# A change to a kernel

A Trainium2 kernel in raw Bass. Each change is traced through the code before it is run; then its result is given, and at the end why.

## The inputs

From the reference program:

~~~python
kernel_name = 'mk_metaformer_d1_conv_nchw512_r4_e4b340'
~~~

The reference program's inputs, by name, type and shape:

~~~text
x: float32 [16, 128, 32, 32]
L0_conv_Wq: float32 [8, 128, 16]
L0_conv_Wk: float32 [8, 128, 16]
L0_conv_Wv: float32 [8, 128, 16]
L0_conv_Wproj: float32 [128, 128]
L0_conv_bproj: float32 [128]
L0_ffn_w_gating: float32 [128, 16]
L0_ffn_w1: float32 [16, 128, 512]
L0_ffn_w2: float32 [16, 512, 128]
~~~

## The kernel

This version passes the check below. Parts that the changes do not touch are left out, as marked.

~~~python
from contextlib import ExitStack
import concourse.bass as bass
from concourse import mybir
FP32 = mybir.dt.float32
F32R = mybir.dt.float32r
BF16 = mybir.dt.bfloat16
I32 = mybir.dt.int32
ALU = mybir.AluOpType
ACT = mybir.ActivationFunctionType
AX = mybir.AxisListType
P = 128
B, C, T = 16, 128, 1024
H, D = 8, 16
HG = 4
G = H // HG
TB = T // P
HALF = T // 2
SCALE = 1.0 / float(D) ** 0.5
LN1_EPS, LN2_EPS = 1e-6, 1e-5
STAGES = G * 2
UNITS = TB * HG
SLOTS = STAGES * UNITS
LEAD = 46
MSLOT = 26
RING = 3
PRING = 16
NORMS = 14
BUSY = (3, 4, 5, 6, 7, 18, 19, 20, 21)
WEIGH_AT = [(0, None)] * UNITS
for _n in range(-1, UNITS // 4 - 1):
    for _part in range(2):
        WEIGH_AT[(4 * _n + 5 if _n else 7) + (1 if _n == 0 else 2) * _part] = (_n, _part)
Q_PART = (0, 0, 1)
K_PART = (0, 1, 0)
STACK = 16 * len(Q_PART)
MPARTS = 2
SIDES = 2
LAYERS = HG // SIDES
SIDE = P // SIDES
MROWS = MPARTS * HG
E = 16
HID = 512
HC = HID // P
CAP = T * 2 * 2 // E
GATE_EPS = 1e-9
REG = B * T + P
ROWW = C + 4
SKIP = 1 << 20
BLOCKS = 2 * B * T // P + E
XR = 8
WR = 4
WLEAD = 2
TAB_STEPS = 15
ROUTE_A, ROUTE_B = 23, 30
def wait(eng, sem, value):
    if isinstance(value, int) and value <= 0:
        return
    eng.wait_ge(sem, value)
def wait_apart(eng, passed, sem, value):
    wait(eng, sem, value)
    if not isinstance(value, int):
        eng.sem_inc(passed, 1)
def ring_free(n):
    return n - RING + 1 if n % SLOTS >= SLOTS % RING else n - SLOTS % RING + 1
def norms_before(b, s):
    return NORMS * b + (-4, 0, 3, 6, 10)[s + 1]
def metaformer(nc, x, wq, wk, wv, wproj, bproj, wgate, w1, w2, out):
    ctx = ExitStack()
    with ctx:
        def sb(name, shape, dt=FP32):
            return ctx.enter_context(nc.sbuf_tensor("sb_" + name, shape, dt))
        def sem(name):
            return ctx.enter_context(nc.semaphore(name))
        x_v = x.rearrange("b c h w -> b c (h w)")
        out_v = out.rearrange("b c h w -> b c (h w)")
        sorted_rows = nc.dram_tensor("sorted_rows", (E * REG + P, ROWW), FP32, kind="Internal").ap()
        expert_out = nc.dram_tensor("expert_out", (2 * B * T, C), FP32, kind="Internal").ap()
        w2_dram = nc.dram_tensor("w2_dram", (E, HID, C), FP32, kind="Internal").ap()
        table_dram = nc.dram_tensor("table_dram", (2, 3 * P), I32, kind="Internal").ap()
        arena_a = sb("arena_a", [P, PRING * HALF])
        probs = arena_a[:, :].rearrange("p (u t) -> p u t", u=PRING)
# ... lines 82 to 86 left out
        stacks_f = arena_b[:, :].bitcast(FP32).rearrange("p (o g l t) -> p o g l t", o=2, g=G, l=LAYERS)
# ... lines 88 to 95 left out
        def cut(n):
            nonlocal at
            at += n
            return arena_c[:, at - n:at]
# ... lines 100 to 113 left out
        v_pad = arena_d[:, :].rearrange("p (j h d) -> p j h d", j=TB, h=H)
# ... lines 115 to 138 left out
        before = counts[:, 0:TB * 3 * E].rearrange("p (j m e) -> p j m e", j=TB, m=3)
# ... lines 140 to 171 left out
        banks = ctx.enter_context(nc.psum_tensor("banks", [P, 8, HALF], FP32))
        ps_score, ps_max = banks[:, 0:RING], banks[:, RING:2 * RING]
        ps_pv, misc = banks[:, 6], banks[:, 7]
# ... lines 175 to 177 left out
        key_rows = sem("key_rows")
# ... lines 179 to 195 left out
        v_placed = sem("v_placed")
# ... lines 197 to 203 left out
        scores_ready = sem("scores_ready")
        exp_done = sem("exp_done")
        pv_done = sem("pv_done")
        norm_steps = sem("norm_steps")
# ... lines 208 to 249 left out
        y_summed = sem("y_summed")
        yt_psum = sem("yt_psum")
        out_ready = sem("out_ready")
        out_stored = [sem(f"out_stored{s}") for s in range(2)]
        gp_passed = sem("gp_passed")
        sp_passed = sem("sp_passed")
        dve_passed = sem("dve_passed")
        SETUP = 19
        SETUP_IDENT = 2
        KEY_ROWS = SIDES
        WEIGHTS = (2 + 1 + H + 1 + 1) * 16
        STACKED = 2 * len(Q_PART) * SIDES * 16
        block = ctx.enter_context(nc.Block())
        @block.sync
        def _(sp):
            def load_x(b):
                wait_apart(sp, sp_passed, xt_psum, 2 * b)
                sp.dma_start(x_in[:, :], x_v[b] if isinstance(b, int) else x_v[bass.ds(b, 1)].rearrange(
                    "a c t -> (a c) t")).then_inc(x_loaded, 16)
            def load_res(b):
                wait_apart(sp, sp_passed, x1_stored, 16 * b)
                wait_apart(sp, sp_passed, lg_psum, b)
                wait_apart(sp, sp_passed, tt_psum, 2 * b)
                sp.dma_start(res[:, :], x_v[b] if isinstance(b, int) else x_v[bass.ds(b, 1)].rearrange(
                    "a c t -> (a c) t")).then_inc(res_loaded, 16)
            def stack(b, g):
                wait_apart(sp, sp_passed, scores_ready, SLOTS * (b - 1) + 2 * UNITS * (g + 1))
                for o, part in ((0, Q_PART), (1, K_PART)):
                    wait_apart(sp, sp_passed, qk_parts, 8 * b + 4 * (o + 1))
                    for r, level in enumerate(part):
                        for s in range(SIDES):
                            to, of = SIDE * s + 16 * r, 64 * g + 32 * s
                            sp.dma_start(stacks_f[to:to + 16, o, g, :, :],
                                         parts[of:of + 32, o, level, :]).then_inc(stacked[g], 16)
            def load_m(b, s):
                g, half = s % STAGES // 2, s % 2
                wait_apart(sp, sp_passed, m_copied, STAGES * b + s + 1)
                for side in range(SIDES):
                    to = SIDE * side + STACK
                    sp.dma_start(stacks_f[to:to + MPARTS, 0, g, :, half * HALF:(half + 1) * HALF],
                                 m_row[MPARTS * LAYERS * side:MPARTS * LAYERS * (side + 1), :]).then_inc(m_loaded, 16)
            def store_x1(b):
                wait_apart(sp, sp_passed, x1_ready, 2 * (b + 1))
                dst = x1_all[:, b, :] if isinstance(b, int) else x1_all[:, bass.ds(b, 1), :].rearrange(
                    "p a t -> p (a t)")
                sp.dma_start(dst, x1[:, :]).then_inc(x1_stored, 16)
            sp.dma_start(x_in[:, :], x_v[0]).then_inc(x_loaded, 16)
            for o, w in ((0, wq), (1, wk)):
# ... lines 298 to 302 left out
                q = 32 * (h % HG) + D * (h // HG)
                sp.dma_start(wp_sb[q:q + D, :], wproj[h * D:(h + 1) * D, :]).then_inc(weights_in, 16)
            sp.dma_start(w2_dram.rearrange("e (c p) d -> (e c) (p d)", p=P),
                         w2.rearrange("e (c p) d -> (e c) (p d)", p=P)).then_inc(w2_copied_out, 16)
            sp.wait_ge(key_rows, KEY_ROWS)
            stack(0, 0)
            load_x(1)
            load_m(0, 0)
            def batch(b, first, last):
                stack(b, 1)
                if not first:
                    store_x1(b - 1)
                load_m(b, 1)
                if not last:
                    wait_apart(sp, sp_passed, xt_psum, 2 * (b + 2))
                    if not (isinstance(b, int) and b + 2 >= B):
                        load_x(b + 2)
                load_m(b, 2)
                if not last:
                    stack(b + 1, 0)
                load_res(b)
                load_m(b, 3)
                if not last:
                    load_m(b, 4)
# ... lines 327 to 330 left out
            batch(B - 1, False, True)
            sp.wait_ge(pv_done, 32 * B)
            sp.wait_ge(scattered, 256 * (B - 1))
            sp.dma_start(w1_all, w1.rearrange("e d h -> d e h")).then_inc(w1_loaded, 16)
# ... lines 335 to 340 left out
            def pad_half(half):
                sp.reg_load(pad_regs, pad_place[0:1, half * E // 2:(half + 1) * E // 2])
                for reg in pad_regs:
                    row = sp.snap(reg, min_val=0, max_val=E * REG)
                    sp.dma_start(sorted_rows[bass.ds(row, P), :], pad_row[:, :]).then_inc(pads_written, 16)
# ... lines 346 to 357 left out
            def load_block(r, s):
                i = XR * r + s
                row = sp.value_load(table[0:1, 1, i:i + 1] if isinstance(i, int) else table[0:1, 1, bass.ds(i, 1)],
                                    min_val=0, max_val=E * REG)
                wait_apart(sp, sp_passed, y_scaled, i - XR + 1)
                wait_apart(sp, sp_passed, dest_copied, i - XR + 1)
                sp.dma_start(blk_in[:, s, :], sorted_rows[bass.ds(row, P), :]).then_inc(blk_loaded[s], 16)
            for s in range(XR):
# ... lines 366 to 371 left out
            def load_y(r, s):
                b = 2 * r + s
                wait_apart(sp, sp_passed, yt_psum, 2 * (b - 1))
                for k in range(2):
                    sp.dma_start(y_in[:, s, k], expert_out[bass.ds(k * B * T + b * T, T), :].rearrange(
                        "(j p) d -> p j d", p=P)).then_inc(y_loaded[s], 16)
            def store_out(r, s):
                b = 2 * r + s
                wait_apart(sp, sp_passed, out_ready, 2 * (b + 1))
                sp.dma_start(out_v[bass.ds(b, 1)].rearrange("a c t -> (a c) t"), o_buf[:, s, :]).then_inc(
                    out_stored[s], 16)
# ... lines 383 to 393 left out
        def _(gp):
            n = 0
            def step(inst):
                nonlocal n
                n += 1
                inst.then_inc(setup, 1)
            def eye(view, pattern, cm, base_, op, fill):
                gp.wait_ge(setup, n)
                step(nc.gpsimd.affine_select(out=view, in_=view, compare_op=op, fill=fill, base=base_,
                                             pattern=pattern, channel_multiplier=cm))
# ... lines 404 to 419 left out
            gp.wait_ge(setup, n)
            for pattern, start, cm, num in (
                ([[0, TB], [-1, E]], E, 0, TB * E), ([[REG, E]], 0, 0, E),
                ([[P, TB], [B * T, 2]], 0, 1, TB * 2), ([[0, 1]], 0, 1, 1), ([[1, 3]], 0, 3, 3),
            ):
                step(nc.gpsimd.iota(iota_i[:, at_i:at_i + num], pattern=pattern, base=start, channel_multiplier=cm))
                at_i += num
            assert n == SETUP, n
            gp.wait_ge(setup, n)
            nc.gpsimd.memset(stacks_f[SIDE + 32:2 * SIDE, 1, :, :, :], 1.0).then_inc(key_rows, 1)
            gp.wait_ge(key_rows, KEY_ROWS)
            def ln_factors(b, which, eps, stats_done, done):
                wait_apart(gp, gp_passed, stats_done, 16 * (b + 1))
                nc.gpsimd.tensor_scalar(ln_var[:, which, :], mean_var[:, which, :, 1], 1.0, eps,
                                        ALU.mult, ALU.add).then_inc(done, 1)
                nc.gpsimd.tensor_scalar(neg_mean[:, which, :], mean_var[:, which, :, 0], -1.0, 0.0,
                                        ALU.mult, ALU.add).then_inc(done, 1)
                wait_apart(gp, gp_passed, done, 3 * b + 2)
                nc.gpsimd.tensor_tensor(out=rstd[:, which, :], in0=ln_var[:, which, :], in1=neg_half[:, :],
                                        op=ALU.pow).then_inc(done, 1)
                wait_apart(gp, gp_passed, done, 3 * b + 3)
            def normalise_x(b):
                ln_factors(b, 0, LN1_EPS, ln1_stats, ln1_scale)
                for j in range(TB):
                    nc.gpsimd.tensor_scalar(xt[:, j, :], xt[:, j, :], neg_mean[:, 0, j:j + 1], rstd[:, 0, j:j + 1],
                                            ALU.add, ALU.mult).then_inc(xt_normed, 1)
            def split_qk(b, i):
                o, half = i // 2, i % 2
                cols = slice(half * HALF, (half + 1) * HALF)
                wait_apart(gp, gp_passed, qk_copied, 4 * b + i + 1)
                nc.gpsimd.tensor_scalar(parts_r[:, o, 0, cols], parts[:, o, 1, cols], 1.0, 0.0, ALU.mult,
                                        ALU.add).then_inc(qk_parts, 1)
                wait_apart(gp, gp_passed, qk_parts, 8 * b + 2 * i + 1)
                nc.gpsimd.tensor_tensor(out=parts_r[:, o, 1, cols], in0=parts[:, o, 1, cols],
                                        in1=parts[:, o, 0, cols], op=ALU.subtract).then_inc(qk_parts, 1)
            def place_v(b, g):
                wait_apart(gp, gp_passed, v_copied, 2 * (b + 1))
                wait_apart(gp, gp_passed, pv_done, 32 * b - 32 + 16 * (g + 1))
                nc.gpsimd.tensor_scalar(v_pad[:, :, HG * g:HG * g + HG, 0:D], v_st[:, :, HG * g:HG * g + HG, :],
                                        1.0, 0.0, ALU.mult, ALU.add).then_inc(v_placed, 1)
            def add_bias(b):
                wait_apart(gp, gp_passed, res_loaded, 16 * (b + 1))
                r3 = res[:, :].rearrange("p (j c) -> p j c", j=TB)
                nc.gpsimd.tensor_tensor(out=r3, in0=r3, in1=bias[:, :].unsqueeze(1).to_broadcast([P, TB, C]),
                                        op=ALU.add).then_inc(res_ready, 1)
            def normalise_tokens(b):
                ln_factors(b, 1, LN2_EPS, ln2_stats, ln2_scale)
                wait_apart(gp, gp_passed, scattered, 256 * b)
                for j in range(TB):
                    nc.gpsimd.tensor_scalar(rows[:, 0, j, 0:C], tok[:, j, :], neg_mean[:, 1, j:j + 1],
                                            rstd[:, 1, j:j + 1], ALU.add, ALU.mult).then_inc(rows_normed, 1)
            def fold(out, tile, op, step, after):
                n, src = E // 2, tile
                while n:
                    dst = folds[:, :, 0:n] if n > 1 else out.unsqueeze(2)
                    step(nc.gpsimd.tensor_tensor(out=dst, in0=src[:, :, 0:n], in1=src[:, :, n:2 * n], op=op))
                    src = folds
                    if n > 1:
                        after()
                    n //= 2
            def place_rows(b):
                count = [0]
                def step(inst):
                    inst.then_inc(route_b, 1)
                    count[0] += 1
                def after():
                    wait_apart(gp, gp_passed, route_b, ROUTE_B * b + count[0])
                def over(t):
                    return t.unsqueeze(1).to_broadcast([P, TB, E])
# ... lines 489 to 532 left out
            def scatter(b, k):
                wait_apart(gp, gp_passed, routed, b + 1)
                wait_apart(gp, gp_passed, rows_copied, 2 * (b + 1))
                for j in range(TB):
                    nc.gpsimd.indirect_dma_start(
                        out=sorted_rows[:, :], out_offset=bass.IndirectOffsetOnAxis(ap=place[:, k, j:j + 1], axis=0),
                        in_=rows[:, k, j, :], in_offset=None).then_inc(scattered, 16)
            gp.wait_ge(weights_in, WEIGHTS)
            normalise_x(0)
            place_v(0, 0)
            def batch(b, first, last):
                place_v(b, 1)
                if not last:
                    normalise_x(b + 1)
                if not last:
                    split_qk(b + 1, 0)
                if not first:
                    normalise_tokens(b - 1)
                if not last:
                    for i in range(1, 4):
                        split_qk(b + 1, i)
                    place_v(b + 1, 0)
                add_bias(b)
                if not first:
                    place_rows(b - 1)
                    scatter(b - 1, 0)
                    scatter(b - 1, 1)
# ... lines 560 to 567 left out
            def scatter_y(r, s):
                wait_apart(gp, gp_passed, y_scaled, XR * r + s + 1)
                wait_apart(gp, gp_passed, dest_copied, XR * r + s + 1)
                nc.gpsimd.indirect_dma_start(
                    out=expert_out[:, :], out_offset=bass.IndirectOffsetOnAxis(ap=blk_dest[:, s % WR:s % WR + 1], axis=0),
                    in_=blk_y[:, s % WR, :], in_offset=None, bounds_check=2 * B * T - 1,
                    oob_is_err=False).then_inc(y_stored[s % WR], 16)
# ... lines 575 to 578 left out
        def _(act):
            def exp_unit(b, u):
                wait(act, scores_ready, SLOTS * b + u + 1)
                if u % 4 == 0:
                    wait(act, pv_done, 32 * b + (u - PRING) // 4 + 1)
                nc.scalar.activation(probs[:, u % PRING, :], ps_score[:, u % RING, :], ACT.Exp,
                                     scale=SCALE).then_inc(exp_done, 1)
            def copy_xt(b, half):
                wait(act, xt_psum, 2 * b + half + 1)
                wait(act, v_psum, 2 * b)
                nc.scalar.activation(xt[:, 4 * half:4 * half + 4, :],
                                     misc[:, :].rearrange("p (j c) -> p j c", j=4), ACT.Copy).then_inc(xt_copied, 1)
            def copy_qk(b, i):
                o, half = i // 2, i % 2
                wait(act, qk_psum, 4 * b + i + 1)
                if i == 0:
                    for g in range(G):
                        wait(act, stacked[g], STACKED * b)
                nc.scalar.activation(parts[:, o, 1, half * HALF:(half + 1) * HALF], misc[:, :],
                                     ACT.Copy).then_inc(qk_copied, 1)
            def copy_v(b, half):
                wait(act, v_psum, 2 * b + half + 1)
                wait(act, v_placed, 2 * b)
                nc.scalar.activation(v_st[:, 4 * half:4 * half + 4, :, :].rearrange("p j h d -> p j (h d)"),
                                     misc[:, :].rearrange("p (j n) -> p j n", j=4), ACT.Copy).then_inc(v_copied, 1)
            def copy_m(b, s):
                k = STAGES * b + s
                wait(act, m_psum, k + 1)
                wait(act, m_loaded, 16 * SIDES * k)
                nc.scalar.activation(m_row[0:MROWS, :], misc[0:MROWS, :], ACT.Copy).then_inc(m_copied, 1)
            def copy_tokens(b, half):
                wait(act, tt_psum, 2 * b + half + 1)
                wait(act, rows_normed, TB * b)
                nc.scalar.activation(tok[:, 4 * half:4 * half + 4, :],
                                     misc[:, :].rearrange("p (j c) -> p j c", j=4), ACT.Copy).then_inc(tok_copied, 1)
            def gate_exponentials(b):
                wait(act, gate_shifted, b + 1)
                nc.scalar.activation(tmp[:, :, :], gat[:, :, :], ACT.Exp).then_inc(gate_exp, 1)
            def copy_rows(b, half):
                wait(act, rows_normed, TB * (b + 1))
                wait(act, scattered, 256 * b)
                js = slice(4 * half, 4 * half + 4)
                nc.scalar.activation(rows[:, 1, js, 0:C], rows[:, 0, js, 0:C], ACT.Copy).then_inc(rows_copied, 1)
            def copy_counts(b):
                wait(act, cs_psum, b + 1)
                wait(act, routed, b)
                nc.scalar.activation(counts[:, :], misc[:, 0:TB * 3 * E + 3 * E], ACT.Copy).then_inc(cs_taken, 1)
# ... lines 626 to 632 left out
            def batch(b, first, last):
                for u in range(SLOTS):
                    exp_unit(b, u)
                    if not last:
                        if u == 2:
                            copy_xt(b + 1, 0)
                        if u == 6:
                            copy_xt(b + 1, 1)
                        if u == 29:
                            copy_qk(b + 1, 0)
                        if u == 42:
                            copy_qk(b + 1, 1)
                        if u == 45:
                            copy_qk(b + 1, 2)
                        if u == 49:
                            copy_qk(b + 1, 3)
                        if u == 52:
                            copy_v(b + 1, 0)
                        if u == 55:
                            copy_v(b + 1, 1)
                    if not first:
                        if u == 23:
                            copy_tokens(b - 1, 0)
                        if u == 25:
                            copy_tokens(b - 1, 1)
                        if u == 41:
                            gate_exponentials(b - 1)
                        if u in (76, 80):
                            copy_rows(b - 1, (u - 76) // 4)
                        if u == 101:
                            copy_counts(b - 1)
                    if u % UNITS == MSLOT + 1 and not (last and u > 96):
                        copy_m(b, u // UNITS + 1)
# ... lines 666 to 675 left out
            def copy_block(r, s):
                i = XR * r + s
                wait(act, blk_tr, i + 1)
                wait(act, hid_psum, i - 1)
                nc.scalar.activation(blk_xt[:, s % 2, :], ps_xt[:, s % 2, 0:P], ACT.Copy).then_inc(blk_tr_copied, 1)
            def block_relu(r, s):
                i = XR * r + s
                wait(act, hid_psum, i + 1)
                wait(act, y_psum, i - 1)
                nc.scalar.activation(hid[:, s % 2, :], ps_h[:, s % 2, :], ACT.Relu).then_inc(hid_done, 1)
# ... lines 686 to 698 left out
        def _(dve):
            def take_max(b, m):
                s, u = m // UNITS, m % UNITS
                side, kh, tl = u % SIDES, u // SIDES % 2, u // (2 * SIDES)
                at = (tl * SIDES + side) * 2 + kh
                wait(dve, max_ready, SLOTS * b + m + 1)
                nc.vector.tensor_reduce(out=m_red[:, s % 2, at:at + 1], in_=ps_max[:, m % SLOTS % RING, :], axis=AX.X,
                                        op=ALU.max).then_inc(max_taken, 1)
            def row_maxima(b, s):
                k = STAGES * b + s
                wait(dve, max_taken, UNITS * (k + 1))
                wait(dve, m_split, 2 * (k - 1))
                nc.vector.tensor_reduce(out=m_neg[:, s % 2, :],
                                        in_=m_red[:, s % 2, :].rearrange("p (n s) -> p n s", s=2),
                                        axis=AX.X, op=ALU.max, negate=True).then_inc(m_ready, 1)
            def split_m(b, s, step):
                k = STAGES * b + s
                neg = m_neg[:, s % 2, :].rearrange("p (l t s) -> p t s l", l=LAYERS, t=HG)
                wait(dve, m_split, 2 * k + step)
                if step == 0:
                    wait(dve, m_ready, k + 1)
                    wait(dve, m_psum, k)
                    nc.vector.tensor_copy(m_parts[:, :, :, 0, :], neg).then_inc(m_split, 1)
                if step == 1:
                    nc.vector.tensor_tensor(out=m_parts[:, :, :, 1, :], in0=neg, in1=m_parts_f[:, :, :, 0, :],
                                            op=ALU.subtract).then_inc(m_split, 1)
            def divide(b, s, step):
                k = STAGES * b + s
                g, half = s % STAGES // 2, s % 2
                wait(dve, norm_steps, norms_before(b, s) + step)
                if step == 0:
                    wait(dve, pv_done, 8 * (k + 1))
                    nc.vector.transpose(o_t[:, :, :].rearrange("p n d -> p (n d)"), ps_pv[:, :]).then_inc(norm_steps, 1)
                if step == 1:
                    nc.vector.reciprocal(o_rec[:, :], o_t[:, :, D]).then_inc(norm_steps, 1)
                if step == 2:
                    nc.vector.tensor_tensor(out=o_n[:, half, :, D * g:D * (g + 1)], in0=o_t[:, :, 0:D],
                                            in1=o_rec[:, :].unsqueeze(2).to_broadcast([P, HALF // 32, D]),
                                            op=ALU.mult).then_inc(norm_steps, 1)
                if step == 3 and g == G - 1:
                    wait(dve, pj_psum, 2 * b if s >= 0 else 2 * (b - 1))
                    nc.vector.transpose(att[:, half * HALF:(half + 1) * HALF],
                                        o_n[:, half, :, :].rearrange("p n d -> p (n d)")).then_inc(norm_steps, 1)
            def norm_stats(b, which, copied, done, j):
                src = xt if which == 0 else tok
                wait(dve, copied, 2 * b + j // 4 + 1)
                nc.vector.bn_stats(stats[:, which, j, :], src[:, j, :]).then_inc(done, 1)
            def norm_means(b, which, done):
                wait_apart(dve, dve_passed, done, 16 * b + TB)
                for j in range(TB):
                    nc.vector.bn_aggr(mean_var[:, which, j, :], stats[:, which, j:j + 1, :]).then_inc(done, 1)
            def add_residual(b, half):
                cols = slice(half * HALF, (half + 1) * HALF)
                wait(dve, pj_psum, 2 * b + half + 1)
                wait(dve, res_ready, b + 1)
                nc.vector.tensor_tensor(out=x1[:, cols], in0=misc[:, :], in1=res[:, cols],
                                        op=ALU.add).then_inc(x1_ready, 1)
            def wide(t, n=E):
                return t.unsqueeze(2).to_broadcast([P, TB, n])
            def choose(b):
                count = [0]
                def step(inst):
                    inst.then_inc(route_a, 1)
                    count[0] += 1
                def after():
                    wait(dve, route_a, ROUTE_A * b + count[0])
# ... lines 765 to 776 left out
                def step(inst):
                    inst.then_inc(route_a, 1)
                    count[0] += 1
                def after():
                    wait(dve, route_a, ROUTE_A * b + count[0])
# ... lines 782 to 833 left out
                yield
                after()
                step(nc.vector.tensor_scalar(small[:, 7, :], small[:, 7, :], GATE_EPS, None, ALU.add))
                yield
                after()
                step(nc.vector.reciprocal(small[:, 7, :], small[:, 7, :]))
                yield
                after()
                assert count[0] == ROUTE_A, count
            nc.vector.memset(stacks_f[32:SIDE, 1, :, :, :], 1.0).then_inc(key_rows, 1)
            for j in range(TB):
                norm_stats(0, 0, xt_copied, ln1_stats, j)
            norm_means(0, 0, ln1_stats)
            dve.wait_ge(setup, SETUP)
            at_i = 0
            for dst, num in ((e_rev[:, :, :].rearrange("p j e -> p (j e)"), TB * E), (reg_base[:, :], E),
                             (dest_f[:, :, :].rearrange("p j k -> p (j k)"), TB * 2), (part_no[:, :], 1),
                             (blk_no[:, :], 3)):
                nc.vector.tensor_copy(dst, iota_i[:, at_i:at_i + num]).then_inc(setup_v, 1)
# ... lines 853 to 855 left out
            for o in range(2):
                for g in range(G):
                    nc.vector.tensor_copy(
                        wq_r[:, o, 64 * g:64 * g + 64].rearrange("c (s d l) -> c s d l", s=SIDES, d=D),
                        wq_in[:, o, HG * g:HG * g + HG, :].rearrange("c (l s) d -> c s d l", s=SIDES)).then_inc(
                        setup_v, 1)
            dve.wait_ge(wg_mean, 1)
            nc.vector.tensor_tensor(out=wg_c[:, :], in0=misc[:, 0:E], in1=wg_sb[:, :],
                                    op=ALU.subtract).then_inc(setup_v, 1)
            dve.wait_ge(setup_v, 11)
            nc.vector.tensor_scalar(wg_c[:, :], wg_c[:, :], -1.0, None, ALU.mult).then_inc(setup_v, 1)
            for i in range(4):
                o, half = i // 2, i % 2
                cols = slice(half * HALF, (half + 1) * HALF)
                dve.wait_ge(qk_copied, i + 1)
                nc.vector.tensor_copy(parts_r[:, o, 0, cols], parts[:, o, 1, cols]).then_inc(qk_parts, 1)
                dve.wait_ge(qk_parts, 2 * i + 1)
                nc.vector.tensor_tensor(out=parts_r[:, o, 1, cols], in0=parts[:, o, 1, cols], in1=parts[:, o, 0, cols],
                                        op=ALU.subtract).then_inc(qk_parts, 1)
            for m in range(LEAD):
# ... lines 876 to 878 left out
                if 0 < m - UNITS < 3:
                    split_m(0, 0, m - UNITS - 1)
            def batch(b, first, last):
                for u in range(SLOTS):
                    m = u + LEAD
                    if not (last and m >= SLOTS):
                        take_max(b, m)
                    if m % UNITS == 0 and not (last and m > SLOTS):
                        row_maxima(b, m // UNITS - 1)
                    if 0 < m % UNITS < 3 and not (last and m > SLOTS + 4):
                        split_m(b, m // UNITS - 1, m % UNITS - 1)
                    if 4 <= u % UNITS < 8 and not (first and u < UNITS):
                        divide(b, u // UNITS - 1, u % UNITS - 4)
                    if not last:
                        if 8 <= u < 16:
                            norm_stats(b + 1, 0, xt_copied, ln1_stats, u - 8)
                        if u == 17:
                            norm_means(b + 1, 0, ln1_stats)
                    if not first:
                        if u == 13:
                            add_residual(b - 1, 0)
                        if u == 17:
                            add_residual(b - 1, 1)
                        if 24 <= u < 32:
                            norm_stats(b - 1, 1, tok_copied, ln2_stats, u - 24)
                        if u == 32:
                            norm_means(b - 1, 1, ln2_stats)
                        if u == 38:
                            choose(b - 1)
                        if u == 44:
                            choice = choose_experts(b - 1)
                        if u >= 44 and u % 2 and u % UNITS not in BUSY:
                            next(choice, None)
# ... lines 912 to 925 left out
            dve.wait_ge(routed, B)
            nc.vector.tensor_scalar(pad_place[:, :], base[:, :], part_no[:, 0:1], None, ALU.add).then_inc(pads_ready, 1)
            tabs = 0
            def tab(inst):
                nonlocal tabs
                tabs += 1
                inst.then_inc(tab_steps, 1)
                dve.wait_ge(tab_steps, tabs)
# ... lines 934 to 937 left out
            def three(t):
                return t.unsqueeze(1).to_broadcast([P, 3, E])
# ... lines 940 to 962 left out
            def experts_of(i):
                dve.reg_load(e_regs, table[0:1, 0, i:i + XR] if isinstance(i, int) else table[0:1, 0, bass.ds(i, XR)])
                return [dve.snap(reg, min_val=0, max_val=E - 1) for reg in e_regs]
            def copy_weights(i, s, e):
                wait(dve, hid_psum, i - WR + 1)
                nc.vector.tensor_copy(w1_blk[:, s % WR, :], w1_all[:, bass.ds(e, 1), :].rearrange(
                    "p a h -> p (a h)")).then_inc(w1_copied, 1)
                wait(dve, y_psum, i - WR + 1)
                nc.vector.tensor_copy(w2_blk[:, s % WR, :], w2_all[:, bass.ds(e, 1), :, :].rearrange(
                    "p a c d -> p (a c d)")).then_inc(w2_copied, 1)
            def scale_y(r, s):
                i = XR * r + s
                wait(dve, y_stored[s % WR], 16 * (XR // WR * r + s // WR))
                wait(dve, blk_loaded[s], 16 * (r + 1))
                nc.vector.tensor_copy(blk_dest[:, s % WR:s % WR + 1], blk_in[:, s, C:C + 1].bitcast(I32)).then_inc(dest_copied, 1)
                wait(dve, y_psum, i + 1)
                nc.vector.tensor_scalar(blk_y[:, s % WR, :], ps_o[:, s % 2, 0:P], blk_in[:, s, C + 1:C + 2], None,
                                        ALU.mult).then_inc(y_scaled, 1)
            def blocks(r, count):
                experts = experts_of(XR * r + WLEAD)
                for s in range(XR):
                    if s < count:
                        copy_weights(XR * r + s + WLEAD, s + WLEAD, experts[s])
                    scale_y(r, s)
# ... lines 987 to 993 left out
            def sum_y(r, s):
                b = 2 * r + s
                wait(dve, y_loaded[s], 32 * (r + 1))
                nc.vector.tensor_tensor(out=y_in[:, s, 0], in0=y_in[:, s, 0], in1=y_in[:, s, 1],
                                        op=ALU.add).then_inc(y_summed, 1)
            def add_x1(r, s):
                b = 2 * r + s
                wait(dve, out_stored[s], 16 * r)
                for half in range(2):
                    cols = slice(half * HALF, (half + 1) * HALF)
                    wait(dve, yt_psum, 2 * b + half + 1)
                    res_b = (x1_all[:, b, cols] if isinstance(b, int) else x1_all[:, bass.ds(b, 1), cols].rearrange(
                        "p a t -> p (a t)"))
                    nc.vector.tensor_tensor(out=o_buf[:, s, cols], in0=ps_y[:, s, half, :], in1=res_b,
                                            op=ALU.add).then_inc(out_ready, 1)
            dve.wait_ge(x1_stored, 16 * B)
            def image_pair(r):
                sum_y(r, 1)
                add_x1(r, 0)
                sum_y(r + 1, 0)
                add_x1(r, 1)
# ... lines 1015 to 1023 left out
        def _(pe):
            freed = [None]
            def misc_free(sem_, value):
                if freed[0] is not None:
                    pe.wait_ge(*freed[0])
                freed[0] = (sem_, value)
            def transpose_x(b, half):
                misc_free(xt_copied, 2 * b + half + 1)
                wait(pe, x_loaded, 16 * (b + 1))
                for j in range(4):
                    last = nc.tensor.transpose(misc[:, j * P:(j + 1) * P],
                                               x_in[:, (4 * half + j) * P:(4 * half + j + 1) * P], ident[:, :])
                last.then_inc(xt_psum, 1)
            def project_qk(b, i):
                o, half = i // 2, i % 2
                misc_free(qk_copied, 4 * b + i + 1)
                wait(pe, xt_normed, TB * (b + 1))
                nc.tensor.matmul(misc[:, :], wq_r[:, o, :], xt[:, 4 * half:4 * half + 4, :], start=True,
                                 stop=True).then_inc(qk_psum, 1)
            def project_v(b, half):
                misc_free(v_copied, 2 * b + half + 1)
                for j in range(4):
                    last = nc.tensor.matmul(misc[:, j * P:(j + 1) * P], xt[:, 4 * half + j, :], wv_sb[:, :, :],
                                            start=True, stop=True)
                last.then_inc(v_psum, 1)
            def max_unit(b, m):
                s, u = m // UNITS, m % UNITS
                bb = b + s // STAGES
                g, half = s % STAGES // 2, s % 2
                side, kh, t, l = u % SIDES, u // SIDES % 2, u // (2 * SIDES) % 4, u // (8 * SIDES)
                rows_of = slice(SIDE * side, SIDE * side + STACK)
                if u == 0 and half == 0:
                    wait(pe, stacked[g], STACKED * (bb + 1))
                wait(pe, max_taken, SLOTS * b + ring_free(m))
                nc.tensor.matmul(ps_max[:, m % SLOTS % RING, :],
                                 qs[rows_of, g, l, half * HALF + t * P:half * HALF + (t + 1) * P],
                                 ks[rows_of, g, l, kh * HALF:(kh + 1) * HALF], start=True,
                                 stop=True).then_inc(max_ready, 1)
            def rows_of_maxima(b, s):
                k = STAGES * b + s
                misc_free(m_copied, k + 1)
                wait(pe, m_split, 2 * (k + 1))
                for t in range(4):
                    last = nc.tensor.transpose(misc[0:MROWS, t * P:(t + 1) * P],
                                               m_parts_f[:, t, :, :, :].rearrange("p s a l -> p (s a l)"), ident[:, :])
                last.then_inc(m_psum, 1)
            def score_unit(b, u):
                s = u // UNITS
                g, half = s // 2, s % 2
                i, h = u % UNITS // HG, u % HG
                l, side = h // SIDES, h % SIDES
                rows_of = slice(SIDE * side, SIDE * side + STACK + MPARTS)
                if u % UNITS == 0:
                    wait(pe, m_loaded, 16 * SIDES * (STAGES * b + s + 1))
                wait(pe, exp_done, SLOTS * b + ring_free(u))
                nc.tensor.matmul(ps_score[:, u % RING, :], ks[rows_of, g, l, i * P:(i + 1) * P],
                                 qs[rows_of, g, l, half * HALF:(half + 1) * HALF], start=True,
                                 stop=True).then_inc(scores_ready, 1)
            def weigh(b, n, part):
                s, i = n // 8, n % 8
                g = s % STAGES // 2
                bb = b + s // STAGES
                if part == 0:
                    if i == 0:
                        wait(pe, norm_steps, norms_before(b, s - 1) + 1)
                        wait(pe, v_placed, 2 * bb + g + 1)
                    wait(pe, exp_done, SLOTS * b + 4 * n + 4)
                cols = slice(part * HALF // 2, (part + 1) * HALF // 2)
                for h in range(HG):
                    last = nc.tensor.matmul(ps_pv[32 * h:32 * h + 32, cols], v_pad[:, i, HG * g + h, :],
                                            probs[:, (4 * n + h) % PRING, cols], start=(i == 0 and part == 0),
                                            stop=(i == TB - 1), skip_group_check=True)
                if part:
                    last.then_inc(pv_done, 1)
            def project_out(b, half):
                misc_free(x1_ready, 2 * b + half + 1)
                wait(pe, norm_steps, NORMS * (b + 1))
                for j in range(4):
                    last = nc.tensor.matmul(misc[:, j * P:(j + 1) * P], att[:, (4 * half + j) * P:(4 * half + j + 1) * P],
                                            wp_sb[:, :], start=True, stop=True)
                last.then_inc(pj_psum, 1)
            def transpose_tokens(b, half):
                misc_free(tok_copied, 2 * b + half + 1)
                wait(pe, x1_ready, 2 * b + half + 1)
                for j in range(4):
                    last = nc.tensor.transpose(misc[:, j * P:(j + 1) * P],
                                               x1[:, (4 * half + j) * P:(4 * half + j + 1) * P], ident[:, :])
                last.then_inc(tt_psum, 1)
            def logits(b):
                misc_free(lg_taken, b + 1)
                for j in range(TB):
                    last = nc.tensor.matmul(misc[:, j * E:(j + 1) * E], x1[:, j * P:(j + 1) * P], wg_c[:, :],
                                            start=True, stop=True)
                last.then_inc(lg_psum, 1)
# ... lines 1118 to 1134 left out
            misc_free(setup_v, 12)
            nc.tensor.matmul(misc[:, 0:E], mean_m[:, :], wg_sb[:, :], start=True, stop=True).then_inc(wg_mean, 1)
            for i in range(4):
                project_qk(0, i)
            project_v(0, 0)
            project_v(0, 1)
            for m in range(LEAD):
                max_unit(0, m)
                if m == 37:
                    rows_of_maxima(0, 0)
            def batch(b, first, last):
                freed[0] = (m_copied, STAGES * b + 1)
                for u in range(SLOTS):
                    if u % 2 == 0:
                        if not (last and u + LEAD >= SLOTS):
                            max_unit(b, u + LEAD)
                        score_unit(b, u)
                    else:
                        score_unit(b, u)
                        if not (last and u + LEAD >= SLOTS):
                            max_unit(b, u + LEAD)
                    n, part = WEIGH_AT[u % UNITS]
                    if part is not None and not (first and u // UNITS * 8 + n < 0):
                        weigh(b, u // UNITS * 8 + n, part)
                    if not last:
                        if u == 1:
                            transpose_x(b + 1, 0)
                        if u == 5:
                            transpose_x(b + 1, 1)
                        if u == 29:
                            project_qk(b + 1, 0)
                        if u == 41:
                            project_qk(b + 1, 1)
                        if u == 44:
                            project_qk(b + 1, 2)
                        if u == 48:
                            project_qk(b + 1, 3)
                        if u == 51:
                            project_v(b + 1, 0)
                        if u == 54:
                            project_v(b + 1, 1)
                    if not first:
                        if u == 13:
                            project_out(b - 1, 0)
                        if u == 17:
                            project_out(b - 1, 1)
                        if u == 22:
                            transpose_tokens(b - 1, 0)
                        if u == 24:
                            transpose_tokens(b - 1, 1)
                        if u == 36:
                            logits(b - 1)
                        if u == 100:
                            count_tokens(b - 1)
                    if u % UNITS == MSLOT and not (last and u > 96):
                        rows_of_maxima(b, u // UNITS + 1)
            batch(0, True, False)
            nc.disable_value_cache = True
            with pe.Fori(1, B - 1) as b:
                batch(b, False, False)
            nc.disable_value_cache = False
            batch(B - 1, False, True)
            weigh(B, -1, 0)
            weigh(B, -1, 1)
            project_out(B - 1, 0)
            project_out(B - 1, 1)
            transpose_tokens(B - 1, 0)
            transpose_tokens(B - 1, 1)
            logits(B - 1)
            count_tokens(B - 1)
            def transpose_block(r, s):
                i = XR * r + s
                wait(pe, blk_loaded[s % XR], 16 * (r + s // XR + 1))
                wait(pe, blk_tr_copied, i - 1)
                nc.tensor.transpose(ps_xt[:, s % 2, 0:P], blk_in[:, s % XR, 0:C], ident[:, :]).then_inc(blk_tr, 1)
            def hidden(r, s):
                i = XR * r + s
                wait(pe, blk_tr_copied, i + 1)
                wait(pe, w1_copied, i + 1)
                wait(pe, hid_done, i - 1)
                for c in range(HC):
                    last = nc.tensor.matmul(ps_h[:, s % 2, c * P:(c + 1) * P], w1_blk[:, s % WR, c * P:(c + 1) * P],
                                            blk_xt[:, s % 2, :], start=True, stop=True)
                last.then_inc(hid_psum, 1)
            def outputs(i, s):
                wait(pe, hid_done, i + 1)
                wait(pe, w2_copied, i + 1)
                wait(pe, y_scaled, i - 1)
                for c in range(HC):
                    last = nc.tensor.matmul(ps_o[:, s % 2, 0:P], hid[:, s % 2, c * P:(c + 1) * P],
                                            w2_blk[:, s % WR, c * P:(c + 1) * P], start=(c == 0), stop=(c == HC - 1))
                last.then_inc(y_psum, 1)
            def block_steps(r, s, first, last):
                if not last:
                    transpose_block(r, s + 1)
                hidden(r, s)
                if not first:
                    outputs(XR * r + s - 1, s - 1)
# ... lines 1233 to 1242 left out
            def transpose_y(r, s):
                b = 2 * r + s
                wait(pe, y_summed, b + 1)
                wait(pe, out_ready, 2 * (b - 1))
                for j in range(TB):
                    last = nc.tensor.transpose(ps_y[:, s, j // 4, j % 4 * P:(j % 4 + 1) * P], y_in[:, s, 0, j, :],
                                               ident[:, :])
                    if j % 4 == 3:
                        last.then_inc(yt_psum, 1)
# ... lines 1252 to 1257 left out
_INS = ['x', 'L0_conv_Wq', 'L0_conv_Wk', 'L0_conv_Wv', 'L0_conv_Wproj', 'L0_conv_bproj', 'L0_ffn_w_gating',
        'L0_ffn_w1', 'L0_ffn_w2']
_OUTS = [((16, 128, 32, 32), 'float32')]
def kernel(**inputs):
# ... lines 1262 to 1267 left out
    for name in _INS:
        a = _np.ascontiguousarray(inputs[name])
        arrays[f"in_{name}_dram"] = a
        args.append(nc.dram_tensor(f"in_{name}_dram", a.shape, _mybir.dt.from_np(a.dtype), kind="ExternalInput").ap())
    for i, (shape, dtype) in enumerate(_OUTS):
        dt = _mybir.dt.from_np(_np.dtype(dtype))
        args.append(nc.dram_tensor(f"out_{i}_dram", shape, dt, kind="ExternalOutput").ap())
# ... lines 1275 to 1279 left out
~~~

## The check

Each version is built for the chip and then run in the instruction-level simulator with its race detector on. The run must end, and the outputs must be finite and agree with the reference within bounds. A version can fail by a data race, a semaphore race, a deadlock, NaN or inf, wrong values, a read of memory that it has not written, or a refusal by the build. The simulator fills memory that was never written with NaN and refuses most reads of bytes that still belong to an earlier tile.

## Change 1, to the kernel above

~~~diff
--- before.py
+++ after.py
@@ -20,16 +20,15 @@
 STAGES = G * 2
 UNITS = TB * HG
 SLOTS = STAGES * UNITS
-LEAD = 46
-MSLOT = 26
+LEAD = 45
+MSLOT = 24
 RING = 3
 PRING = 16
 NORMS = 14
 BUSY = (3, 4, 5, 6, 7, 18, 19, 20, 21)
-WEIGH_AT = [(0, None)] * UNITS
+WEIGH_AT = [None] * UNITS
 for _n in range(-1, UNITS // 4 - 1):
-    for _part in range(2):
-        WEIGH_AT[(4 * _n + 5 if _n else 7) + (1 if _n == 0 else 2) * _part] = (_n, _part)
+    WEIGH_AT[4 * _n + 6 if _n else 7] = _n
 Q_PART = (0, 0, 1)
 K_PART = (0, 1, 0)
 STACK = 16 * len(Q_PART)
@@ -38,6 +37,7 @@
 LAYERS = HG // SIDES
 SIDE = P // SIDES
 MROWS = MPARTS * HG
+MAX_ROWS = SIDE - MPARTS
 E = 16
 HID = 512
 HC = HID // P
@@ -256,7 +256,7 @@
         dve_passed = sem("dve_passed")
         SETUP = 19
         SETUP_IDENT = 2
-        KEY_ROWS = SIDES
+        KEY_ROWS = 2 * SIDES
         WEIGHTS = (2 + 1 + H + 1 + 1) * 16
         STACKED = 2 * len(Q_PART) * SIDES * 16
         block = ctx.enter_context(nc.Block())
@@ -272,8 +272,8 @@
                 wait_apart(sp, sp_passed, tt_psum, 2 * b)
                 sp.dma_start(res[:, :], x_v[b] if isinstance(b, int) else x_v[bass.ds(b, 1)].rearrange(
                     "a c t -> (a c) t")).then_inc(res_loaded, 16)
-            def stack(b, g):
-                wait_apart(sp, sp_passed, scores_ready, SLOTS * (b - 1) + 2 * UNITS * (g + 1))
+            def stack(b, g, late=0):
+                wait_apart(sp, sp_passed, scores_ready, SLOTS * (b - 1) + (2 * UNITS if g == 0 else SLOTS + late))
                 for o, part in ((0, Q_PART), (1, K_PART)):
                     wait_apart(sp, sp_passed, qk_parts, 8 * b + 4 * (o + 1))
                     for r, level in enumerate(part):
@@ -285,7 +285,7 @@
                 g, half = s % STAGES // 2, s % 2
                 wait_apart(sp, sp_passed, m_copied, STAGES * b + s + 1)
                 for side in range(SIDES):
-                    to = SIDE * side + STACK
+                    to = SIDE * side + MAX_ROWS
                     sp.dma_start(stacks_f[to:to + MPARTS, 0, g, :, half * HALF:(half + 1) * HALF],
                                  m_row[MPARTS * LAYERS * side:MPARTS * LAYERS * (side + 1), :]).then_inc(m_loaded, 16)
             def store_x1(b):
@@ -309,7 +309,7 @@
             load_x(1)
             load_m(0, 0)
             def batch(b, first, last):
-                stack(b, 1)
+                stack(b, 1, 0 if first else 4)
                 if not first:
                     store_x1(b - 1)
                 load_m(b, 1)
@@ -426,6 +426,7 @@
                 at_i += num
             assert n == SETUP, n
             gp.wait_ge(setup, n)
+            nc.gpsimd.memset(stacks_f[SIDE + 32:2 * SIDE, 0, :, :, :], 0.0).then_inc(key_rows, 1)
             nc.gpsimd.memset(stacks_f[SIDE + 32:2 * SIDE, 1, :, :, :], 1.0).then_inc(key_rows, 1)
             gp.wait_ge(key_rows, KEY_ROWS)
             def ln_factors(b, which, eps, stats_done, done):
@@ -840,6 +841,7 @@
                 yield
                 after()
                 assert count[0] == ROUTE_A, count
+            nc.vector.memset(stacks_f[32:SIDE, 0, :, :, :], 0.0).then_inc(key_rows, 1)
             nc.vector.memset(stacks_f[32:SIDE, 1, :, :, :], 1.0).then_inc(key_rows, 1)
             for j in range(TB):
                 norm_stats(0, 0, xt_copied, ln1_stats, j)
@@ -1051,7 +1053,7 @@
                 bb = b + s // STAGES
                 g, half = s % STAGES // 2, s % 2
                 side, kh, t, l = u % SIDES, u // SIDES % 2, u // (2 * SIDES) % 4, u // (8 * SIDES)
-                rows_of = slice(SIDE * side, SIDE * side + STACK)
+                rows_of = slice(SIDE * side, SIDE * side + MAX_ROWS)
                 if u == 0 and half == 0:
                     wait(pe, stacked[g], STACKED * (bb + 1))
                 wait(pe, max_taken, SLOTS * b + ring_free(m))
@@ -1072,29 +1074,26 @@
                 g, half = s // 2, s % 2
                 i, h = u % UNITS // HG, u % HG
                 l, side = h // SIDES, h % SIDES
-                rows_of = slice(SIDE * side, SIDE * side + STACK + MPARTS)
+                rows_of = slice(SIDE * side, SIDE * (side + 1))
                 if u % UNITS == 0:
                     wait(pe, m_loaded, 16 * SIDES * (STAGES * b + s + 1))
                 wait(pe, exp_done, SLOTS * b + ring_free(u))
                 nc.tensor.matmul(ps_score[:, u % RING, :], ks[rows_of, g, l, i * P:(i + 1) * P],
                                  qs[rows_of, g, l, half * HALF:(half + 1) * HALF], start=True,
                                  stop=True).then_inc(scores_ready, 1)
-            def weigh(b, n, part):
+            def weigh(b, n):
                 s, i = n // 8, n % 8
                 g = s % STAGES // 2
                 bb = b + s // STAGES
-                if part == 0:
-                    if i == 0:
-                        wait(pe, norm_steps, norms_before(b, s - 1) + 1)
-                        wait(pe, v_placed, 2 * bb + g + 1)
-                    wait(pe, exp_done, SLOTS * b + 4 * n + 4)
-                cols = slice(part * HALF // 2, (part + 1) * HALF // 2)
+                if i == 0:
+                    wait(pe, norm_steps, norms_before(b, s - 1) + 1)
+                    wait(pe, v_placed, 2 * bb + g + 1)
+                wait(pe, exp_done, SLOTS * b + 4 * n + 4)
                 for h in range(HG):
-                    last = nc.tensor.matmul(ps_pv[32 * h:32 * h + 32, cols], v_pad[:, i, HG * g + h, :],
-                                            probs[:, (4 * n + h) % PRING, cols], start=(i == 0 and part == 0),
-                                            stop=(i == TB - 1), skip_group_check=True)
-                if part:
-                    last.then_inc(pv_done, 1)
+                    last = nc.tensor.matmul(ps_pv[32 * h:32 * h + 32, :], v_pad[:, i, HG * g + h, :],
+                                            probs[:, (4 * n + h) % PRING, :], start=(i == 0), stop=(i == TB - 1),
+                                            skip_group_check=True)
+                last.then_inc(pv_done, 1)
             def project_out(b, half):
                 misc_free(x1_ready, 2 * b + half + 1)
                 wait(pe, norm_steps, NORMS * (b + 1))
@@ -1145,17 +1144,12 @@
             def batch(b, first, last):
                 freed[0] = (m_copied, STAGES * b + 1)
                 for u in range(SLOTS):
-                    if u % 2 == 0:
-                        if not (last and u + LEAD >= SLOTS):
-                            max_unit(b, u + LEAD)
-                        score_unit(b, u)
-                    else:
-                        score_unit(b, u)
-                        if not (last and u + LEAD >= SLOTS):
-                            max_unit(b, u + LEAD)
-                    n, part = WEIGH_AT[u % UNITS]
-                    if part is not None and not (first and u // UNITS * 8 + n < 0):
-                        weigh(b, u // UNITS * 8 + n, part)
+                    score_unit(b, u)
+                    if not (last and u + LEAD >= SLOTS):
+                        max_unit(b, u + LEAD)
+                    n = WEIGH_AT[u % UNITS]
+                    if n is not None and not (first and u // UNITS * 8 + n < 0):
+                        weigh(b, u // UNITS * 8 + n)
                     if not last:
                         if u == 1:
                             transpose_x(b + 1, 0)
@@ -1194,8 +1188,7 @@
                 batch(b, False, False)
             nc.disable_value_cache = False
             batch(B - 1, False, True)
-            weigh(B, -1, 0)
-            weigh(B, -1, 1)
+            weigh(B, -1)
             project_out(B - 1, 0)
             project_out(B - 1, 1)
             transpose_tokens(B - 1, 0)
~~~

### Trace

1. Hunks, in order.
 - Constants: `LEAD` 46→45, `MSLOT` 26→24. `WEIGH_AT` holds one `n` per entry instead of `(n, part)`. `MAX_ROWS = SIDE - MPARTS` = 62 is new.
 - `KEY_ROWS` 2→4, a threshold on semaphore `key_rows`.
 - `stack` gains `late`, which shifts its `scores_ready` wait. `load_m` targets row `SIDE*side + 62` instead of `+48`. `batch` on SP passes `late` = 0 or 4.
 - GpSimd and VectorE each add a memset of 0.0 on `stacks_f[..., 0, ...]` with a `key_rows` increment.
 - `max_unit` contracts 62 rows and `score_unit` contracts all 64 of a side.
 - `weigh` loses `part`: full 512 columns per matmul, `pv_done` on the last.
 - The PE `batch` always issues score before max. The tail calls `weigh(B, -1)` once.

2. Row layout. Rows 0..47 of a side come from `stack`, 48..61 are filler and 62..63 receive maxima. Is the filler written before it is read? VectorE memsets 32..63 and GpSimd 96..127, with 0.0 for `o=0` and 1.0 for `o=1`. The filler products are 0·1 = 0, and rows 62, 63 give m·1. The `max_unit` slice ends at row 62, so maxima stay out of it. The memsets also cover rows 32..47, but `sp.wait_ge(key_rows, KEY_ROWS)` stands before `stack(0, 0)`. Four increments exist (two VectorE, two GpSimd), and 4 needs all of them. Start partitions are 32 and 96 for memsets, 0 and 64 for matmuls. Closed.

3. `stack(b, 1)`: for b=0 the bound is 128·(−1)+128+0 = 0, so no wait. For b=1 it is 0+128+4 = 132, the fourth score of batch 1. The first g=1 maxima of that batch come at m=64, which is u=19 with `LEAD` 45. SP can therefore stack between u=3 and u=19. `stack(b, 0)` keeps 128(b−1)+64. No cycle arises there.

4. `load_m` over old rows 62..63: the last readers are scores of the previous batch. `load_m(b,1)` follows `stack(b,0)`, which saw 64 scores of b−1; `load_m(b,2)` follows `stack(b,1)`, which saw all 128. The readers are finished.

5. `WEIGH_AT`: n=−1→2, 0→7, 1→10, 2→14, …, 6→30. `weigh` at u=10 waits `exp_done` 128b+8, and score 10 is already issued, so ScalarE can supply it. `exp_unit` at u=20 waits `pv_done` 32b+2, which is n=0 and 1, issued at u=7 and 10. At u=32 it needs 5, which is n=4 at u=22. At u=48 it needs 9, which is global n=8 at u=39. Each producer precedes its consumer.
 Each matmul covers 512 fp32 columns, one bank, and the heads write separate 32-partition quadrants. `start=(i == 0)` clears each quadrant once per stage. The overwrite of `ps_pv` waits `norm_steps` norms_before+1, meaning the transpose in `divide` step 0 at DVE u=4 is finished, while PE asks at u=7. Sound.

6. Maxima timing with `LEAD` 45. On VectorE `m % 32 == 0` falls at u=19 (m=64), so `row_maxima(b,1)` runs there and `split_m` at u=20 and 21. It needs max units up to m=66, which PE issues at u=21. PE runs `rows_of_maxima(b,1)` at u=24 and waits `m_split`; that is available. In the prologue `rows_of_maxima(0,0)` at m=37 still lies inside `range(45)`.

7. `MSLOT` also decides where `rows_of_maxima` sits in the chain on `misc`. Does the wait in `misc_free` remain reachable at u=24? In batch 0 (`first`) the previous `misc` user is `transpose_x(1, 1)` at u=5. Its freeing condition is `xt_copied`, given by ScalarE after `exp_unit` at u=6. PE at u=24 passes.

8. Batch 1, PE, u=24. In code order: `score_unit(b, 24)`, `max_unit(b, 69)`, no `weigh` (entry 24 is None; 22 and 26 are the used ones), then `if u == 24: transpose_tokens(b - 1, 1)`. That call runs `misc_free(tok_copied, 2 * b + half + 1)`: it waits for half 0's copy and leaves `freed[0] = (tok_copied, 2)` for token batch 0. Half 0's copy follows ScalarE's `exp_unit` 23, so it is satisfied. Last in the same iteration comes `if u % UNITS == MSLOT`, with 24 == 24, so `rows_of_maxima(1, 1)` executes `pe.wait_ge(tok_copied, 2)`.

9. Who raises `tok_copied` to 2? ScalarE's `if u == 25: copy_tokens(b - 1, 1)`, a line the diff leaves alone. In that loop iteration `exp_unit(b, 25)` comes first: `wait(act, scores_ready, SLOTS * b + u + 1)` = 128+26 = 154. PE has issued scores 0..24 of batch 1, so `scores_ready` can reach only 128+25 = 153. Score 25 is issued in PE's iteration u=25, behind the `tok_copied` wait. PE waits for ScalarE and ScalarE waits for PE.

10. Can either side slip past? The only printed increment of `tok_copied` is in `copy_tokens`, and the only printed increment of `scores_ready` is in `score_unit`. Each is on the engine that is blocked. The Trainium skill's tensor-engine page says only LDWEIGHTS may be pulled ahead while matmuls stay in program order, and score 25 is a matmul behind an explicit wait. With the former `MSLOT` 26, PE had issued scores 25 and 26 before waiting, so ScalarE could reach the copy; moving it two slots removes that room. The cycle is closed on every schedule.

11. Other `misc` neighbours at the new slot. At u=56 the freeing copy is `copy_v(b + 1, 1)` at ScalarE u=55, needing score 55, already issued. At u=88 the prior user is `rows_of_maxima` of u=56, copied at u=57. At u=120 the prior is `count_tokens` at 100, copied at 101. `project_qk(b+1, 0)` at u=29 waits for `copy_m` at u=25. Only u=24 of non-first batches is tight.

12. Could something fail earlier, in batch 0 or at build? Operand ranges are legal as far as printed, the new memsets are ordered by `key_rows`, and bank use matches the semaphores. The left-out arena aliases (lines 82 to 86 and 88 to 95) and VectorE lines 876 to 878 are not printed and are left aside here. The forecast is that batch 0 runs through and the run then stops in batch 1, with PE at `tok_copied` ≥ 2 and ScalarE at `scores_ready` ≥ 154.

Verdict before the run: it deadlocks (chance of passing: 3 in 100).

### Result

The version deadlocked.

~~~text
DeadlockException: Deadlock detected!
simulate(): machine quiescent with 8 timeline(s) still parked — deadlock:
  Core 0: PE waits for ACT, ACT waits for PE.
  The program has branches, so an instruction said to be still to come may never run.
  Core 0: PE is stuck at I-10144 (FusedRegOps, just before kernel.py:1069): tok_copied (Sem137) is 1 and must be >= 2. ACT I-2189 (Activation, kernel.py:613) adds 1 on each pass of its loop, and ACT is stuck in that loop at I-2200; 5 more instructions would add to it.
  Core 0: ACT is stuck at I-2200 (Activation, kernel.py:585): scores_ready (Sem128) is 153 and must be >= 154. PE I-6551 (Matmult, kernel.py:1081) adds 1 on each pass of its loop, and PE is stuck in that loop at I-10144; 255 more instructions would add to it.
  Core 0: DVE is stuck at I-3972 (TensorReduce, kernel.py:706): max_ready (Sem121) is 198 and must be >= 199. PE I-6557 (Matmult, kernel.py:1060) adds 1 on each pass of its loop, and PE is stuck in that loop at I-10144; 210 more instructions would add to it.
  Core 0: PL is stuck at I-1026 (EventSemaphore, just before kernel.py:451): qk_copied (Sem114) is 8 and must be >= 9. ACT I-2245 (Activation, kernel.py:598) would add 1, but comes 19 instructions after I-2200, where ACT is stuck; 3 more instructions would add to it.
  Core 0: SP is stuck at I-183 (EventSemaphore, just before kernel.py:289): m_copied (Sem126) is 5 and must be >= 6. ACT I-2216 (Activation, ke
~~~

## Trying a fix

Steps 8 to 10 found this: PE holds at tok_copied 1 of 2, ACT at scores_ready 153 of 154, because MSLOT 24 puts rows_of_maxima ahead of score 25. A repair can let score 25 issue first; MSLOT 25 does so and moves ScalarE's copy_m along.

~~~diff
--- before.py
+++ after.py
@@ -22,5 +22,5 @@
 SLOTS = STAGES * UNITS
 LEAD = 45
-MSLOT = 24
+MSLOT = 25
 RING = 3
 PRING = 16
~~~

At u=25 PE issues score 25 before the tok_copied wait, so ScalarE reaches its copy; copy_m then follows exp_unit 26. The slots 57, 89 and 121 find their freeing copies reachable, and project_qk at 29 follows copy_m at 26. VectorE splits the maxima by u=21. The remaining risk is a fault in batch 1 or later that the deadlock hid, in the new filler rows, the late stack or the left-out lines; the printed waits cover the first two. Chance of passing: 88 in 100.

The patched version passed the check.

The run confirms that the wait cycle is gone and that no fault behind it fails the check; it was not run on a chip. The patch cures the fault and adds no wait. It gives up one of the two slots by which the change moved `MSLOT`. Moving only `copy_tokens(b - 1, 1)` to `u == 24` would also break the cycle, untried. No run tested the other hunks singly.

## Why change 1 failed

The rule that decides the case is issue order: a wait on one engine must not stand before an instruction that the engine raising the semaphore needs first. The Trainium skill's tensor-engine page keeps matmuls in program order and lets only LDWEIGHTS be pulled ahead, and ScalarE's queue is strict FIFO, so a chip would hang too (not run). Before the change, the later `MSLOT` protected these lines.

The trace in hindsight. Steps 8 to 10 decided it, and they hold. The result settles step 12's doubt about an earlier stop: the version was built and got into batch 1, so the build refused neither the new memsets nor the 62- and 64-row operands. Steps 2 to 5, on the filler rows, the later `stack` and the merged `weigh`, are supported by the patched version's pass, which keeps those edits, though no run tested one of them alone. Step 12 explicitly left the omitted lines aside.

To carry over. When a step that waits for a shared PSUM bank is moved earlier in one engine's unrolled loop, find the copy that frees the bank and check that every result of the waiting engine which the copy's engine must consume first is issued before the wait.
